# A change to a kernel

A Trainium2 kernel in Tile. Each change is traced through the code before it is run; then its result is given, and at the end why.

## The inputs

From the reference program:

~~~python
kernel_name = 'mk_gnn_preln_d1_gnn_r8_0cdbfd'
_drawn_inputs = setup_inputs
def setup_inputs(seed: int=0):
    np.random.seed(seed)
    _w = jnp.asarray
    def _rec_inputs():
        import jax
        import jax.numpy as jnp
        _gk = jax.random.key(seed)
        x = -0.0008691 + 1 * jax.random.normal(jax.random.fold_in(_gk, 1), (6250, 128), jnp.float32)
        _s = jax.random.randint(jax.random.fold_in(_gk, 2), (100000,), 0, 6250, jnp.int32)
        _d = jax.random.randint(jax.random.fold_in(_gk, 3), (100000,), 0, 6250, jnp.int32)
        _loop = jnp.arange(6250, dtype=jnp.int32)
        src = jnp.concatenate([_s, _d, _loop])
        dst = jnp.concatenate([_d, _s, _loop])
        _o = jnp.argsort(dst, stable=True)
        src = src[_o]
        dst = dst[_o]
        return (x, src, dst)
    x, src, dst = _rec_inputs()
    def _L0_gnn_setup():
        import jax, jax.numpy as jnp
        import numpy as np
        N_NODES = 1250
        N_EDGES = 80000
        IN_CH = 128
        OUT_CH = 128
        key = jax.random.key(seed)
        k1, k2, k3, k4 = jax.random.split(key, 4)
        x = jax.random.normal(k1, (N_NODES, IN_CH), dtype=jnp.float32)
        edge_index = jax.random.randint(k2, (2, N_EDGES), 0, N_NODES, dtype=jnp.int64)
        bound = 1.0 / np.sqrt(2 * IN_CH)
        W = jax.random.uniform(k3, (OUT_CH, 2 * IN_CH), dtype=jnp.float32, minval=-bound, maxval=bound)
        b = jax.random.uniform(k4, (OUT_CH,), dtype=jnp.float32, minval=-bound, maxval=bound)
        return {'x': x, 'W': W, 'b': b, 'edge_index': edge_index}
    _L0_gnn_all = _L0_gnn_setup()
    _L0_gnn_in = {k: v for k, v in _L0_gnn_all.items() if k in ('W', 'b')}
    del _L0_gnn_all
    return {'x': x, 'src': src, 'dst': dst, 'L0_gnn_W': _L0_gnn_in['W'], 'L0_gnn_b': _L0_gnn_in['b']}
def setup_inputs(seed=0):
    import zlib
    import numpy as np
    out = dict(_drawn_inputs(seed))
    spreads = {}
    factors = {}
    for name, (base, spread) in spreads.items():
        noise = np.random.default_rng([zlib.crc32(name.encode()), seed]).standard_normal(out[name].shape)
        drawn = base * np.exp(spread * noise) if base else spread * noise
        out[name] = jnp.asarray(drawn.astype(out[name].dtype))
    for name, factor in factors.items():
        out[name] = (out[name] * factor).astype(out[name].dtype)
    return out
~~~

## The kernel

This version passes the check below. Parts that the changes do not touch are left out, as marked.

~~~python
import math
from contextlib import ExitStack
import concourse.bass as bass
import concourse.tile as tile
from concourse import mybir
from concourse.masks import make_identity
F32 = mybir.dt.float32
BF16 = mybir.dt.bfloat16
I32 = mybir.dt.int32
I16 = mybir.dt.int16
F16 = mybir.dt.float16
F32R = mybir.dt.float32r
AF = mybir.ActivationFunctionType
ALU = mybir.AluOpType
PSUM = bass.MemoryType.PSUM
DRAM = bass.MemoryType.DRAM
P = 128
FMAX = float.fromhex("0x1.fffffep+127")
BMAX = float.fromhex("0x1p+125")
BIG = 1.0e38
EPS = 1e-5
MAGIC = 12582912.0
L = 125
LD = 49
WIN = 1792
REST = 512
SH = 43
U = 8
GB = 6
TL = 10
def divisor_near(n, target, most):
    return min((d for d in range(1, most + 1) if n % d == 0), key=lambda d: abs(d - target))
def gnn_kernel(tc, x, src, dst, W, b, out):
    nc = tc.nc
    N, C = x.shape
    E = src.shape[0]
    Q = N // L
    assert C == P and Q * L == N and Q <= 50 and P * LD >= N and E >= WIN
    SB = divisor_near(E, max(math.isqrt(E), 1 + E // 400), 2048)
    NB = E // SB
    assert NB <= 512
    W2 = WIN
    NBLK = W2 // P
    assert W2 % P == 0
    NS = REST
    NG = NS // U
    assert NS % U == 0
    GQ = 10
    KF = 64 + Q
    LASTD = N - (P - 1) * LD
    SPLIT = ((0, L // 16 * 16), (L // 16 * 16, L))
    V = nc.vector
    G_ = nc.gpsimd
    A_ = nc.scalar
    T_ = nc.tensor
    def at(ap, offset, pattern):
        return bass.AP(tensor=ap.tensor, offset=ap.offset + offset, ap=pattern)
    def gather(o, table, idx):
        G_.indirect_dma_start(out=o, out_offset=None, in_=table,
                              in_offset=bass.IndirectOffsetOnAxis(ap=idx, axis=0))
    with ExitStack() as ctx:
        const = ctx.enter_context(tc.tile_pool(name="const", bufs=1))
        dram = ctx.enter_context(tc.tile_pool(name="dram", bufs=1, space=DRAM))
        Bt = dram.tile([N, C], F32, name="Bt")
        At = dram.tile([N, C], F32, name="At")
        SelD = dram.tile([KF, Q, L + 1], F16, name="SelD")
        M = dram.tile([P * NS, C], F32, name="M")
        M_v = M.rearrange("(p k) c -> p k c", k=NS)
        bad = const.tile([1, 1], I32, name="bad")
        ident = const.tile([P, P], F32, name="ident")
        with ExitStack() as body:
            body.enter_context(tc.manual_schedule())
            keep = body.enter_context(tc.tile_pool(name="keep", bufs=1))
            rows = body.enter_context(tc.tile_pool(name="rows", bufs=GB))
            identb = keep.tile([P, P], BF16, name="identb")
            Bp = keep.tile([L + 1, 2, Q, C], F32R, name="Bp")
            Sel = keep.tile([KF, Q, L + 1], F16, name="Sel")
            TQ = keep.tile([P, P * NBLK], BF16, name="TQ")
            TD = keep.tile([P, P * NBLK], BF16, name="TD")
            TV = keep.tile([P, P * NBLK], BF16, name="TV")
            Vf = [keep.tile([KF, TL * LD], F16, name=f"Vf{i}") for i in range(2)]
            vbias = keep.tile([Q, 3], F32, name="vbias")
            ridx = keep.tile([P, REST], I32, name="ridx")
            sdl = keep.tile([P, NS], F32, name="sdl")
            slim = keep.tile([P, NS], F32, name="slim")
            badc = keep.tile([P, 16], F32, name="badc")
            ones = keep.tile([P, P], F32, name="ones")
            nbias = keep.tile([P, LD + 1], F32, name="nbias")
            ends = keep.tile([P, LD + 1], F32, name="ends")
            last_e = keep.tile([P, LD], I32, name="last_e")
            limp = keep.tile([P, LD], F32, name="limp")
            rowbase = keep.tile([P, 1], F32, name="rowbase")
            R48 = keep.tile([P, LD % U, C], F32, name="R48")
            Gt = [None] * NG
            state = {"gathered": 0, "ran": 0, "prev": None}
            def gather_group():
                i = state["gathered"]
                state["gathered"] = i + 1
                G = rows.tile([P, U, C], F32, name="G")
                Gt[i] = G
                for j in range(U):
                    k = i * U + j
                    gather(G[:, j], Bt[:, :], ridx[:, k:k + 1])
            def stream_step():
# ... lines 105 to 109 left out
                G = Gt[i]
# ... lines 111 to 117 left out
            def extract(d):
                g, j = divmod(d, U)
                if j == 0:
                    Rt.append(rows.tile([P, U, C], F32, name="G") if g < LD // U else R48)
                gather(Rt[g][:, j], M[:, :], last_e[:, d:d + 1])
            def limit(d):
                g, j = divmod(d, U)
                G_.tensor_scalar(Rt[g][:, j], Rt[g][:, j], limp[:, d:d + 1], None, op0=ALU.min)
            tiles = [(l0, min(TL, P - l0)) for l0 in range(0, P, TL)]
            cols = [nl * LD for _, nl in tiles]
            hotx = ExitStack()
            oneh, hots = {}, []
            def onehots(t):
                if t >= len(tiles):
                    return []
                l0, nl = tiles[t]
                m = nl * NBLK
                s = slice(l0 * NBLK, l0 * NBLK + m)
                oq = hots[t % 2].tile([P, Q, NBLK * TL], BF16, name="OHQ")
                od = hots[t % 2].tile([P, LD, NBLK * TL], BF16, name="OHD")
                oneh[t] = (oq, od)
                return [lambda a=a: V.tensor_scalar(oq[:, a, :m], TQ[:, s], float(a), None, op0=ALU.is_equal)
                        for a in range(Q)] + \
                       [lambda a=a: V.scalar_tensor_tensor(od[:, a, :m], TD[:, s], float(a + 1), TV[:, s],
                                                           op0=ALU.is_equal, op1=ALU.mult) for a in range(LD)]
            def products(t, bank):
                if t >= len(tiles):
                    return []
                l0, nl = tiles[t]
                n = cols[t]
                st = {}
                f = Vf[t % 2]
                def mat(l, b_):
                    if l == 0 and b_ == 0:
                        st["v"] = bank()[:Q, :TL * LD]
                    oq, od = oneh[t]
                    c = l * NBLK + b_
                    T_.matmul(st["v"][:, l * LD:(l + 1) * LD], oq[:, :, c], od[:, :, c],
                              start=b_ == 0, stop=b_ == NBLK - 1)
                def rows_u():
                    A_.activation(f[:Q, :n], st["v"][:, :n], AF.Identity, bias=vbias[:, 0:1])
                def rows_t():
                    A_.activation(st["v"][:, :n], st["v"][:, :n], AF.Square, bias=vbias[:, 1:2])
                    A_.activation(f[64:64 + Q, :n], st["v"][:, :n], AF.Identity, scale=0.5, bias=vbias[:, 2:3])
                return [lambda l=l, b_=b_: mat(l, b_) for l in range(nl) for b_ in range(NBLK)] + [rows_u, rows_t]
            with ExitStack() as pre:
                pool = pre.enter_context(tc.tile_pool(name="pre", bufs=1))
                cmp_ = ExitStack()
                work = cmp_.enter_context(tc.tile_pool(name="work", bufs=3, side="right"))
                ps_d = pre.enter_context(tc.tile_pool(name="ps_d", bufs=1, space=PSUM))
                ps_t = pre.enter_context(tc.tile_pool(name="ps_t", bufs=1, space=PSUM))
                ps_m = pre.enter_context(tc.tile_pool(name="ps_m", bufs=3, space=PSUM))
                dup = ps_d.tile([P, W2], F32, name="dup")
                lasts_i = pool.tile([1, NB], I32, name="lasts_i")
# ... lines 172 to 177 left out
                def load_x(g, engines):
                    n = min(U, Q - g * U)
                    if g not in xg:
                        xg[g] = rows.tile([P, U, C], F32, name="G") if n == U else pool.tile([P, n, C], F32, name="xt")
                    for e, (p0, p1) in zip(engines, SPLIT):
                        e.dma_start(xg[g][p0:p1, :n], x_q[p0:p1, g * U:g * U + n])
                load_x(0, (nc.sync, A_))
                w_sb = pool.tile([P, 2 * C], F32, name="w_sb")
                A_.dma_start(w_sb, W)
                load_x(1, (nc.sync, A_))
                b_sb = pool.tile([1, C], F32, name="b_sb")
                A_.dma_start(b_sb, at(b, 0, [[C, 1], [1, C]]))
                load_x(2, (nc.sync, A_))
                thr = pool.tile([P, 1], F32, name="thr")
# ... lines 192 to 194 left out
                eps = pool.tile([L, 1], F32, name="eps")
# ... lines 196 to 198 left out
                negid = pool.tile([P, P], F32R, name="negid")
                V.tensor_scalar_mul(negid, ident, -1.0)
                onesb = pool.tile([3, P], BF16, name="onesb")
                V.memset(onesb, 1.0)
                rr = pool.tile([KF, L + 1], F32, name="rr")
                part = pool.tile([KF, 1], F32, name="part")
                on = pool.tile([KF, 2], F32, name="on")
                r64 = pool.tile([KF, L + 1], F32, name="r64")
                cm = pool.tile([KF, L + 1], F16, name="cm")
                G_.iota(rr, pattern=[[1, L + 1]], base=-63, channel_multiplier=0, allow_small_or_imprecise_dtypes=True)
                dg = pool.tile([Q, 2, L + 1], F16, name="dg")
# ... lines 210 to 215 left out
                lasts_f = pool.tile([1, NB], F32, name="lasts_f")
                V.tensor_copy(lasts_f, lasts_i)
                p = ps_m.tile([P, 512], F32, name="pm")
                T_.matmul(p[:, :NB], ones[:1, :], lasts_f, start=True, stop=True)
                junk = pool.tile([P, WIN], BF16, name="junk")
                below = pool.tile([P, 1], F32, name="below")
                below_i = pool.tile([P, 1], I32, name="below_i")
                within = pool.tile([P, 1], F32, name="within")
                begin = pool.tile([P, 1], F32, name="begin")
                begin_i = pool.tile([P, 1], I32, name="begin_i")
# ... lines 226 to 228 left out
                dwin = pool.tile([P, WIN], I32, name="dwin")
                swin = pool.tile([P, WIN], I32, name="swin")
                blk = swin[:, :SB]
                gather(blk, dst.rearrange("(b s) -> b s", s=SB), below_i[:, 0:1])
                kk = pool.tile([P, REST], F32, name="kk")
                stats = pool.tile([L, Q, 6], F32, name="stats")
                mv = pool.tile([L, Q, 2], F32, name="mv")
                rstd = pool.tile([L, Q], F32, name="rstd")
                nmr = pool.tile([L, Q], F32, name="nmr")
                def moments(g):
                    for q in range(g * U, min(g * U + U, Q)):
                        V.bn_stats(stats[:, q], xg[g][:L, q % U])
                    for q in range(g * U, min(g * U + U, Q)):
                        V.bn_aggr(mv[:, q], stats[:, q])
                def group(g):
                    return slice(g * U, min(g * U + U, Q))
                def scales_a(g):
                    A_.activation(rstd[:, group(g)], mv[:, group(g), 1], AF.Sqrt, bias=eps)
                def scales_b(g):
                    r = rstd[:, group(g)]
                    V.reciprocal(r, r)
                    V.scalar_tensor_tensor(nmr[:, group(g)], mv[:, group(g), 0], -1.0, r, op0=ALU.mult, op1=ALU.mult)
                w12 = pool.tile([P, C], F32, name="w12")
# ... lines 252 to 262 left out
                bb = pool.tile([1, 3, C], BF16, name="bb")
                bl = pool.tile([1, C], F32, name="bl")
                b3 = pool.tile([3, 2, C], BF16, name="b3")
# ... lines 266 to 271 left out
                qa = pool.tile([P, W2], F32, name="qa")
# ... lines 273 to 280 left out
                for g in (3, 4, 5, 6):
                    xg[g] = rows.tile([P, U, C], F32, name="G") if g < 6 else pool.tile([P, Q % U, C], F32, name="xt")
# ... lines 283 to 287 left out
                pb = ps_m.tile([P, 512], F32, name="pm")
                T_.matmul(pb[:1, :P], begin, ident, start=True, stop=True)
                bs = pool.tile([1, 2 * P - 1], F32, name="bs")
                wT = pool.tile([P, 2 * C], F32, name="wT")
                p = ps_m.tile([P, 512], F32, name="pm")
                T_.transpose(p[:, :C], w_sb[:, C:], ident)
                T_.transpose(p[:, C:2 * C], w12, ident)
                scales_b(0)
                moments(1)
                V.tensor_copy(bs[:, :P], pb[:1, :P])
                A_.copy(wT, p[:, :2 * C])
                scales_a(1)
                G_.memset(Sel.rearrange("p q m -> p (q m)").bitcast(F32), 0.0)
                G_.memset(Bp_last[1], 0.0)
                G_.iota(kk, pattern=[[1, REST]], base=1, channel_multiplier=0, allow_small_or_imprecise_dtypes=True)
                for v in Vf:
                    G_.memset(v, 1.0)
                G_.iota(nbias, pattern=[[-2, LD + 1]], base=-1, channel_multiplier=0,
                        allow_small_or_imprecise_dtypes=True)
                G_.iota(rowbase, pattern=[[1, 1]], base=0, channel_multiplier=NS, allow_small_or_imprecise_dtypes=True)
                for i, v in enumerate((62.0, 61.5, -0.125)):
                    G_.memset(vbias[:, i:i + 1], v)
                nc.sync.dma_start(SelD, Sel)
                for i, k in enumerate((0, 64)):
                    nc.sync.dma_start(at(SelD, k * Q * (L + 1), [[(Q + 1) * (L + 1), Q], [1, L + 1]]), dg[:, i])
                for q in range(2):
# ... lines 314 to 317 left out
                dlc = pool.tile([P, WIN], BF16, name="dlc")
                q16 = pool.tile([P, W2], BF16, name="q16")
                KA = work.tile([P, 64 + W2], I16, name="KA", bufs=1)
                KB = work.tile([P, 64 + W2], I16, name="KB", bufs=1)
                first = pool.tile([P, W2], BF16, name="first")
                val = pool.tile([P, W2], BF16, name="val")
                csum = pool.tile([P, W2], F16, name="csum")
                nres = pool.tile([P, 1], F32, name="nres")
                todo = []
                filler = todo.append
                def pop(n=1):
                    for _ in range(min(n, len(todo))):
                        todo.pop(0)()
# ... lines 331 to 336 left out
                filler(lambda: V.memset(KB[:, :64], -1.0))
                filler(lambda: V.scalar_tensor_tensor(KA[:, 64:], dlc, 64.0, q16, op0=ALU.mult, op1=ALU.add))
                filler(lambda: V.tensor_copy(KB[:, 64:], KA[:, 63:63 + W2]))
                def count(e, s):
                    for c0 in range(0, W2, 512):
                        c1 = min(c0 + 512, W2)
                        T_.matmul(dup[:, c0:c1], identb, e[:, c0:c1], start=s == 1, stop=s == SH + 1)
                def shift(s):
                    e = work.tile([P, W2], BF16, name="eq")
                    i1 = KB[:, 65 - s:65 - s + W2] if s % 2 else KA[:, 64 - s:64 - s + W2]
                    V.tensor_tensor(e, KA[:, 64:], i1, ALU.is_equal)
                    count(e, s)
                def deep():
                    s = SH + 1
                    e = work.tile([P, W2], BF16, name="eq")
                    V.memset(e[:, :s], 0.0)
                    V.tensor_tensor(e[:, s:], dlc[:, s:], dlc[:, :W2 - s], ALU.is_equal)
                    count(e, s)
                for s in range(1, SH + 1):
                    filler(lambda s=s: shift(s))
                filler(deep)
                filler(cmp_.close)
                first_hots = []
                def some_hots(n):
                    if not hots:
                        hots.append(hotx.enter_context(tc.tile_pool(name="hot0", bufs=1, side="right",
                                                                    reuse_waits="tile")))
                        first_hots.extend(onehots(0))
                    for f in first_hots[:n]:
                        first_hots.pop(0)()
                for n in range(0, Q, 10):
                    filler(lambda: some_hots(10))
                def turned(s, t, b0):
                    t_v = t.rearrange("p (l b) -> p b l", b=NBLK)
                    g = min(4, NBLK - b0)
                    pt = ps_m.tile([P, 4, P], BF16, name="ptb", tag="pm")
                    for j in range(g):
                        T_.transpose(pt[:, j], s[:, (b0 + j) * P:(b0 + j + 1) * P], identb)
                    A_.copy(t_v[:, b0:b0 + g], pt[:, :g])
                filler(lambda: V.scalar_tensor_tensor(junk[:, 1:], dlf[:, 1:], 1.0, dlf[:, :WIN - 1], op0=ALU.mult,
                                                      op1=ALU.is_lt, accum_out=badc[:, 0:1]))
                filler(lambda: V.scalar_tensor_tensor(junk[:, 1:], dlf[:, 1:], -1.0, dlf[:, :WIN - 1], op0=ALU.add,
                                                      op1=ALU.is_gt, accum_out=badc[:, 2:3]))
                res = junk
                pk = dwin
# ... lines 382 to 386 left out
                filler(lambda: V.tensor_tensor(res, val, first, ALU.subtract))
                filler(lambda: V.scalar_tensor_tensor(qa, q16, float(-L), swin, op0=ALU.mult, op1=ALU.add))
                filler(lambda: V.scalar_tensor_tensor(val, qa, float(-L), first, op0=ALU.add, op1=ALU.mult))
                for b0 in range(0, NBLK, 4):
                    filler(lambda b0=b0: turned(val, TV, b0))
                for n in range(0, LD, 7):
                    filler(lambda: some_hots(7))
                filler(lambda: V.tensor_scalar(first, res, -1.0, 1.0, op0=ALU.mult, op1=ALU.add))
                filler(lambda: V.tensor_tensor_scan(csum, first, first, 0.0, op0=ALU.add, op1=ALU.max))
                filler(lambda: V.scalar_tensor_tensor(pk, dlc, 8192.0, swin, op0=ALU.mult, op1=ALU.add))
                filler(lambda: V.tensor_tensor(sh_, csum, res, ALU.mult))
                filler(lambda: V.tensor_scalar(sh_, sh_, 19, None, op0=ALU.logical_shift_left))
                filler(lambda: V.tensor_tensor(pk, pk, sh_, ALU.bitwise_or))
                def move(i):
                    n = W2 - (1 << i)
                    V.tensor_scalar(sh_[:, :n], pk[:, 1 << i:], 1 << (19 + i), None, op0=ALU.bitwise_and)
                    V.copy_predicated(pk[:, :n], sh_[:, :n], pk[:, 1 << i:])
                for i in range(11):
                    filler(lambda i=i: move(i))
                def spread():
                    V.tensor_scalar(ridx, pk[:, :REST], 8191, None, op0=ALU.bitwise_and)
                    V.tensor_scalar(nres, csum[:, W2 - 1:W2], -1.0, float(W2), op0=ALU.mult, op1=ALU.add)
                    V.tensor_scalar(sh_[:, :REST], pk[:, :REST], 13, 63, op0=ALU.logical_shift_right,
                                    op1=ALU.bitwise_and)
                    V.tensor_scalar(kk, kk, nres, 63.0, op0=ALU.is_gt, op1=ALU.mult)
                    V.tensor_tensor(sdl, sh_[:, :REST], kk, ALU.max)
                    s = slim[:, 1:NS]
                    V.tensor_tensor(s, sdl[:, 1:NS], sdl[:, :NS - 1], ALU.is_equal)
                    V.tensor_scalar(s, s, -0.5, FMAX, op0=ALU.add, op1=ALU.mult)
                filler(spread)
                ln = ExitStack()
                lw = ln.enter_context(tc.tile_pool(name="lw", bufs=3))
                st = {}
                pts = ps_t.tile([P, 2, 2, P], F32, name="pt")
                def norm(i, j):
                    q = 2 * i + j
                    if j == 0:
                        st["xn", i] = lw.tile([L, 2, C], F32, name="xn")
                        st["pt", i] = pts[:, i % 2]
                    A_.activation(st["xn", i][:, j], xg[q // U][:L, q % U], AF.Identity, scale=rstd[:, q:q + 1],
                                  bias=nmr[:, q:q + 1])
                def turn(i):
                    for j in range(2):
                        T_.transpose(st["pt", i][:, j, :L], st["xn", i][:, j], ident[:L, :L])
                def relu(i):
                    st["hT", i] = lw.tile([P, 2, P], F32, name="hT")
                    A_.activation(st["hT", i][:, :, :L], st["pt", i][:, :, :L], AF.Relu)
                def weigh(i, j):
                    if j == 0:
                        st["pm", i] = ps_m.tile([P, 2, 2 * C], F32, name="pm")
                    pm = st["pm", i]
                    T_.matmul(pm[:L, j], st["hT", i][:, j, :L], wT, start=j == 0, stop=False, skip_group_check=True)
                    if j == 1:
                        T_.matmul(pm[:L, :, C:], onesb[:, :L], b3, start=False, stop=False, skip_group_check=True)
                def keep_all(i):
                    if i % 2 == 0:
                        st["ba", i // 2] = lw.tile([L, 4, 2 * C], F32, name="ba", bufs=2)
                    A_.copy(st["ba", i // 2][:, i % 2 * 2:i % 2 * 2 + 2], st["pm", i][:L])
                def piece(i, e):
                    A_.copy(Bp[:L, e, 2 * i:2 * i + 2], st["pm", i][:L, :, :C])
                def less(i, e):
                    T_.matmul(st["pm", i][:L, :, :C], negid[:L, :L], Bp[:L, e, 2 * i:2 * i + 2], start=False,
                              stop=True, skip_group_check=True)
                def store(i):
                    if i % 2 or i == NH - 1:
                        q0, q1 = i // 2 * 4, 2 * i + 2
                        for o, c in ((Bt_q, 0), (At_q, C)):
                            for p0, p1 in SPLIT:
                                nc.sync.dma_start(o[p0:p1, q0:q1], st["ba", i // 2][p0:p1, :q1 - q0, c:c + C])
                early = [(s, t, b0) for b0 in range(0, NBLK, 4) for s, t in ((q16, TQ), (dlc, TD))]
                NH = Q // 2
                for i in range(NH + 2):
# ... lines 459 to 484 left out
                    if new:
                        turn(i)
                    for a in early[:1 if i >= 4 else 0]:
                        turned(*early.pop(0))
                pop(len(todo))
                bank0 = ps_m.tile([P, 512], F32, name="pm")
                for f in products(0, lambda: bank0):
                    f()
                ln.close()
                while state["gathered"] < 2:
                    gather_group()
                V.tensor_scalar(badc[:, 1:2], nres, float(REST), None, op0=ALU.is_gt)
                V.tensor_tensor(bs[:, P:], bs[:, 1:P], bs[:, :P - 1], ALU.subtract)
                V.tensor_scalar(junk[:1, :P - 1], bs[:, P:], float(WIN), None, op0=ALU.is_ge, op1=ALU.add,
                                accum_out=badc[:1, 3:4])
                V.tensor_scalar(badc[:1, 4:5], bs[:, P - 1:P], float(E - WIN), None, op0=ALU.is_lt)
                V.tensor_scalar(badc[:1, 6:7], bs[:, 0:1], 0.0, None, op0=ALU.is_gt)
                V.tensor_scalar(badc[:1, 8:9], lasts_f[:, NB - 1:NB], float(N - 1), None, op0=ALU.is_lt)
                for c, t, n, v in ((5, nmr, Q, float.fromhex("0x1p10")), (7, w_sb, 2 * C, float.fromhex("0x1p90")), (9, b_sb, C, float.fromhex("0x1p90"))):
# ... lines 504 to 507 left out
                    for a in (o, o2):
                        V.tensor_scalar(a, a, -1.0, float(n), op0=ALU.mult, op1=ALU.add)
            with ExitStack() as main:
                accp = main.enter_context(tc.tile_pool(name="accp", bufs=1, reuse_waits="tile"))
                acc = accp.tile([P, P * LD], F32, name="acc")
                hots.append(hotx.enter_context(tc.tile_pool(name="hot1", bufs=1, side="right", reuse_waits="tile")))
                mid = ExitStack()
                ohp = mid.enter_context(tc.tile_pool(name="ohp", bufs=2, reuse_waits="tile"))
                two = mid.enter_context(tc.tile_pool(name="two", bufs=2, reuse_waits="tile"))
                ps_z = mid.enter_context(tc.tile_pool(name="ps_z", bufs=3, space=PSUM, reuse_waits="tile"))
                ps_s = mid.enter_context(tc.tile_pool(name="ps_s", bufs=2, space=PSUM, reuse_waits="tile"))
                ps_v = mid.enter_context(tc.tile_pool(name="ps_v", bufs=1, space=PSUM, reuse_waits="tile"))
                pairs = [(t, i) for t in range(len(tiles)) for i in range(0, Q, 2)]
                NP_ = Q // 2
                def z_and_onehot(t, i):
                    n = cols[t]
                    oh = ohp.tile([L + 1, 2, 512], F32R, name="oh")
                    for j in range(2):
                        z = ps_z.tile([L + 1, 512], F32, name="z")
                        T_.matmul(z[:, :n], Sel[:, i + j], Vf[t % 2][:, :n], start=True, stop=True)
                        A_.activation(oh[:, j, :n], z[:, :n], AF.Relu)
                    return oh
                def some(fs, left):
                    for f in fs[:-(-len(fs) // max(left, 1))]:
                        fs.pop(0)()
                def sign(c):
                    dump = two.tile([P, NS], BF16, name="dump", bufs=1)
                    A_.activation(dump, sdl, AF.Sign, scale=2.0, bias=nbias[:, c:c + 1], accum_out=ends[:, c:c + 1])
                oh = z_and_onehot(*pairs[0])
                soon, hot_fs, mats = onehots(1), [], []
                taken = limited = 0
                xa = None
                acc2 = None
                for k, (t, i) in enumerate(pairs):
                    n = cols[t]
                    left = NP_ - i // 2
                    if i == 0:
                        acc2 = two.tile([P, 2, 512], F32, name="acc2")
                        if t == len(tiles) - 1:
                            hotx.close()
                            fin = main.enter_context(tc.tile_pool(name="fin", bufs=3, side="right",
                                                                  reuse_waits="tile"))
                            xa = fin.tile([P, LD, C], F32, name="xa", bufs=1)
                            G_.memset(xa[96:, LASTD:], 0.0)
                            xo = fin.tile([P, LD, C], F32, name="xo", bufs=1)
                            G_.memset(xo[96:, LASTD:], 0.0)
                            for s, o in ((At, xa), (x, xo)):
                                for p0, p1, g in ((0, P - 16, LD), (P - 16, P - 1, LD), (P - 1, P, LASTD)):
                                    nc.sync.dma_start(o[p0:p1, :g],
                                                      at(s, p0 * LD * C, [[LD * C, p1 - p0], [1, g * C]]))
                        mats = products(t + 1, lambda: ps_v.tile([P, 512], F32, name="pv"))
                        if t:
                            hot_fs = onehots(t + 2)
                    if t == 0 and i == 20:
                        hot_fs = onehots(2)
                    if t or not soon:
                        some(mats, left - 2)
                    nxt = z_and_onehot(*pairs[k + 1]) if k + 1 < len(pairs) else None
                    ps = ps_s.tile([P, 2, 512], F32, name="ps")
                    for j in range(2):
                        for e in range(2):
                            T_.matmul(ps[:, j, :n], Bp[:, e, i + j], oh[:, j, :n], start=e == 0, stop=e == 1)
                    if i == 0:
                        V.tensor_copy(acc2[:, :, :n], ps[:, :, :n])
                    else:
                        V.tensor_tensor(acc2[:, :, :n], acc2[:, :, :n], ps[:, :, :n], ALU.max)
# ... lines 574 to 578 left out
                    if state["ran"] == NS:
                        for d in range(taken, min(taken + 2, LD)):
                            extract(d)
                        taken = min(taken + 2, LD)
                        while limited < (taken - U if taken < LD else LD):
                            limit(limited)
                            limited += 1
                    if xa is not None and i >= 24 and (i - 24) // 2 * 4 < LD:
                        d = (i - 24) // 2 * 4
                        ds_ = slice(d, min(d + 4, LD))
                        G_.tensor_tensor(xa[:, ds_], xa[:, ds_], xo[:, ds_], ALU.add)
                    some(soon, 10 - i // 2)
                    some(hot_fs, left)
                    oh = nxt
                    if i == Q - 2:
                        c0 = tiles[t][0] * LD
                        V.tensor_tensor(acc[:, c0:c0 + n], acc2[:, 0, :n], acc2[:, 1, :n], ALU.max)
                    if t == 1:
                        sign(i)
                        sign(i + 1)
                    if t == 3 and i == 0:
                        V.tensor_scalar(ends, ends, -0.5, 0.5 * NS, op0=ALU.mult, op1=ALU.add)
                        V.tensor_tensor(limp, ends[:, 1:], ends[:, :LD], ALU.is_gt)
                        V.tensor_scalar(limp, limp, -0.5, FMAX, op0=ALU.add, op1=ALU.mult)
# ... lines 603 to 606 left out
                ps_f = main.enter_context(tc.tile_pool(name="ps_f", bufs=4, space=PSUM, reuse_waits="tile"))
                p = ps_f.tile([P, 4, P], F32, name="pf")
                T_.matmul(p[:1, 0, :16], ones[:, :1], badc, start=True, stop=True)
                acc_v = acc.rearrange("c (p d) -> c d p", d=LD)
                for d0 in range(0, LD, U):
                    g = min(U, LD - d0)
                    o = fin.tile([P, U, C], F32, name="o", bufs=2)
                    for j0 in range(0, g, 4):
                        j1 = min(j0 + 4, g)
                        pf = ps_f.tile([P, 4, P], F32, name="pf")
# ... lines 617 to 619 left out
                    if d0 == 0:
                        bsum = fin.tile([1, 1], F32, name="bsum", bufs=1)
# ... lines 622 to 631 left out
        EB = divisor_near(E, P, P)
        beyond = nc.values_load(bad[0:1, 0:1], min_val=0, max_val=1 << 24)
        with tc.If(beyond > 0):
            with tc.tile_pool(name="any", bufs=1) as pool, tc.tile_pool(name="any2", bufs=2) as work, \
                    tc.tile_pool(name="ps_a", bufs=2, space=PSUM) as ps_a:
                BT = pool.tile([P, N], F32, name="BT")
                best = pool.tile([P, N], F32, name="best")
                V.memset(best, -FMAX)
                for n in range(Q):
                    t = work.tile([L, C], F32, name="t")
                    nc.sync.dma_start(t, Bt[n * L:(n + 1) * L, :])
                    p = ps_a.tile([P, P], F32, name="pa")
                    T_.transpose(p[:, :L], t, ident[:L, :L])
                    V.tensor_copy(BT[:, n * L:(n + 1) * L], p[:, :L])
                sd = pool.tile([1, 2, EB], I32, name="sd")
# ... lines 647 to 654 left out
                for n in range(Q):
                    R = work.tile([L, C], F32, name="R")
                    a = work.tile([L, C], F32, name="a")
                    xo = work.tile([L, C], F32, name="xo")
                    none = work.tile([L, C], F32, name="none")
                    mask = work.tile([L, C], I32, name="mask")
                    nc.sync.dma_start(a, At[n * L:(n + 1) * L, :])
                    nc.sync.dma_start(xo, x[n * L:(n + 1) * L, :])
                    p = ps_a.tile([P, P], F32, name="pa")
# ... lines 664 to 670 left out
_INS = ["x", "src", "dst", "L0_gnn_W", "L0_gnn_b"]
def kernel(**inputs):
# ... lines 673 to 677 left out
    for name in _INS:
        a = np.ascontiguousarray(inputs[name])
        arrays[f"in_{name}"] = a
        args.append(nc.dram_tensor(f"in_{name}", a.shape, mybir.dt.from_np(a.dtype), kind="ExternalInput").ap())
    args.append(nc.dram_tensor("out_x", inputs["x"].shape, F32, kind="ExternalOutput").ap())
# ... lines 683 to 687 left out
~~~

## The check

Each version is built for the chip and then run in the instruction-level simulator with its race detector on. The run must end, and the outputs must be finite and agree with the reference within bounds. A version can fail by a data race, a semaphore race, a deadlock, NaN or inf, wrong values, a read of memory that it has not written, or a refusal by the build. The simulator fills memory that was never written with NaN and refuses most reads of bytes that still belong to an earlier tile. Tile gives a tile its slot at its first write; tiles of one tag take their slots in the order in which the code first writes them, while other ready work may be reordered; a deadlock over slots is found when the kernel is built. The race detector takes semaphore waits and drains, with what follows from them, as order. Queue order serves between TensorE's matmuls and transposes, except in the row-tile case below; on another engine it does not order a compute instruction's write after an earlier compute instruction's read, whatever the distance. It also counts as data races, when nothing orders them, two engines on one PSUM bank and 32-partition quadrant, reads included; two matmuls from different row tiles of one tiling mode into one bank and quadrant; and two Pool instructions in which different Q7 cores both read or both write the same 16 partitions, the cores being counted from each operand's start partition. A wait on an engine's compute instruction covers its earlier compute instructions. Most reads of SBUF or PSUM bytes last written under another tensor's name are refused, padding included.

## Change 1, to the kernel above

~~~diff
--- before.py
+++ after.py
@@ -28,6 +28,7 @@
 U = 8
 GB = 6
 TL = 10
+NEAR = 4
 def divisor_near(n, target, most):
     return min((d for d in range(1, most + 1) if n % d == 0), key=lambda d: abs(d - target))
 def gnn_kernel(tc, x, src, dst, W, b, out):
@@ -45,7 +46,12 @@
     NS = REST
     NG = NS // U
     assert NS % U == 0
-    GQ = 10
+    lo = [max(0, b * P * N // E - NEAR) for b in range(NBLK)]
+    hi = [min(LD - 1, (b + 1) * P * N // E + NEAR) for b in range(NBLK)]
+    within_ = [[b for b in range(NBLK) if lo[b] <= d <= hi[b]] for d in range(LD)]
+    NBM = max(len(w) for w in within_)
+    assert all(w and w == list(range(w[0], w[-1] + 1)) for w in within_)
+    assert all(w[0] >= v[0] for v, w in zip(within_, within_[1:]))
     KF = 64 + Q
     LASTD = N - (P - 1) * LD
     SPLIT = ((0, L // 16 * 16), (L // 16 * 16, L))
@@ -75,11 +81,13 @@
             identb = keep.tile([P, P], BF16, name="identb")
             Bp = keep.tile([L + 1, 2, Q, C], F32R, name="Bp")
             Sel = keep.tile([KF, Q, L + 1], F16, name="Sel")
-            TQ = keep.tile([P, P * NBLK], BF16, name="TQ")
-            TD = keep.tile([P, P * NBLK], BF16, name="TD")
-            TV = keep.tile([P, P * NBLK], BF16, name="TV")
+            TQ = keep.tile([P, NBLK, P], BF16, name="TQ")
+            TD = keep.tile([P, NBLK, P], BF16, name="TD")
+            TV = keep.tile([P, NBLK, P], BF16, name="TV")
             Vf = [keep.tile([KF, TL * LD], F16, name=f"Vf{i}") for i in range(2)]
             vbias = keep.tile([Q, 3], F32, name="vbias")
+            sbias = keep.tile([P, Q], F32, name="sbias")
+            Diff = keep.tile([P, P], F32, name="Diff")
             ridx = keep.tile([P, REST], I32, name="ridx")
             sdl = keep.tile([P, NS], F32, name="sdl")
             slim = keep.tile([P, NS], F32, name="slim")
@@ -129,37 +137,59 @@
             oneh, hots = {}, []
             def onehots(t):
                 if t >= len(tiles):
-                    return []
+                    return [], []
                 l0, nl = tiles[t]
-                m = nl * NBLK
-                s = slice(l0 * NBLK, l0 * NBLK + m)
-                oq = hots[t % 2].tile([P, Q, NBLK * TL], BF16, name="OHQ")
-                od = hots[t % 2].tile([P, LD, NBLK * TL], BF16, name="OHD")
+                h = hots[t % 2]
+                oq = h.tile([P, Q + 1, NBLK, TL], BF16, name="OHQ")
+                od = h.tile([P, (LD - 1) * NBM * TL + NBLK * TL], BF16, name="OHD")
                 oneh[t] = (oq, od)
-                return [lambda a=a: V.tensor_scalar(oq[:, a, :m], TQ[:, s], float(a), None, op0=ALU.is_equal)
-                        for a in range(Q)] + \
-                       [lambda a=a: V.scalar_tensor_tensor(od[:, a, :m], TD[:, s], float(a + 1), TV[:, s],
-                                                           op0=ALU.is_equal, op1=ALU.mult) for a in range(LD)]
+                ls = slice(l0, l0 + nl)
+                def ends_():
+                    for a, f in ((0, 1.0), (Q, -1.0)):
+                        G_.memset(oq[:, a], f)
+                def sgn(a):
+                    A_.activation(oq[:, a, :, :nl], TQ[:, :, ls], AF.Sign, scale=2.0, bias=sbias[:, a:a + 1])
+                def val_of(d):
+                    bs_ = slice(within_[d][0], within_[d][-1] + 1)
+                    o = od[:, d * NBM * TL:d * NBM * TL + NBLK * TL].rearrange("p (b l) -> p b l", l=TL)
+                    V.scalar_tensor_tensor(o[:, bs_, :nl], TD[:, bs_, ls], float(d + 1), TV[:, bs_, ls],
+                                           op0=ALU.is_equal, op1=ALU.mult)
+                if t < 2:
+                    ends_()
+                return [lambda a=a: sgn(a) for a in range(1, Q)], [lambda d=d: val_of(d) for d in range(LD)]
             def products(t, bank):
                 if t >= len(tiles):
                     return []
                 l0, nl = tiles[t]
                 n = cols[t]
+                m = n // 2
                 st = {}
                 f = Vf[t % 2]
-                def mat(l, b_):
-                    if l == 0 and b_ == 0:
-                        st["v"] = bank()[:Q, :TL * LD]
+                def mat(k, b_, odd):
+                    if k == 0 and b_ == 0 and not odd:
+                        st["v"] = bank()
                     oq, od = oneh[t]
-                    c = l * NBLK + b_
-                    T_.matmul(st["v"][:, l * LD:(l + 1) * LD], oq[:, :, c], od[:, :, c],
-                              start=b_ == 0, stop=b_ == NBLK - 1)
+                    l = 2 * k + odd
+                    w = hi[b_] - lo[b_] + 1
+                    o = st["v"][64 * odd:64 * odd + Q + 1, k * LD + lo[b_]:k * LD + hi[b_] + 1]
+                    r = at(od, lo[b_] * NBM * TL + b_ * TL + l, [list(od.ap[0]), [NBM * TL, w]])
+                    T_.matmul(o, oq[:, :, b_, l], r, start=k == 0 and b_ == 0, stop=b_ == NBLK - 1,
+                              skip_group_check=True)
+                def out_():
+                    st["s"] = hots[t % 2].tile([P, TL // 2 * LD], F32, name="vs")
+                    for r in (0, 64):
+                        A_.copy(st["s"][r:r + Q + 1, :m], st["v"][r:r + Q + 1, :m])
+                def diff():
+                    for j, r in enumerate((0, 64)):
+                        T_.matmul(st["v"][:, j * m:j * m + m], Diff[r:r + Q + 1], st["s"][r:r + Q + 1, :m],
+                                  start=True, stop=True)
                 def rows_u():
-                    A_.activation(f[:Q, :n], st["v"][:, :n], AF.Identity, bias=vbias[:, 0:1])
+                    A_.activation(f[:Q, :n], st["v"][:Q, :n], AF.Identity, bias=vbias[:, 0:1])
                 def rows_t():
-                    A_.activation(st["v"][:, :n], st["v"][:, :n], AF.Square, bias=vbias[:, 1:2])
-                    A_.activation(f[64:64 + Q, :n], st["v"][:, :n], AF.Identity, scale=0.5, bias=vbias[:, 2:3])
-                return [lambda l=l, b_=b_: mat(l, b_) for l in range(nl) for b_ in range(NBLK)] + [rows_u, rows_t]
+                    A_.activation(st["v"][:Q, :n], st["v"][:Q, :n], AF.Square, bias=vbias[:, 1:2])
+                    A_.activation(f[64:64 + Q, :n], st["v"][:Q, :n], AF.Identity, scale=0.5, bias=vbias[:, 2:3])
+                return [lambda k=k, b_=b_, o=o: mat(k, b_, o) for k in range(nl // 2) for b_ in range(NBLK)
+                        for o in (0, 1)], [out_, diff, rows_u, rows_t]
             with ExitStack() as pre:
                 pool = pre.enter_context(tc.tile_pool(name="pre", bufs=1))
                 cmp_ = ExitStack()
@@ -297,11 +327,21 @@
                 V.tensor_copy(bs[:, :P], pb[:1, :P])
                 A_.copy(wT, p[:, :2 * C])
                 scales_a(1)
+                LOb = work.tile([P, W2], BF16, name="LOb", bufs=1)
+                HIb = work.tile([P, W2], BF16, name="HIb", bufs=1)
                 G_.memset(Sel.rearrange("p q m -> p (q m)").bitcast(F32), 0.0)
                 G_.memset(Bp_last[1], 0.0)
                 G_.iota(kk, pattern=[[1, REST]], base=1, channel_multiplier=0, allow_small_or_imprecise_dtypes=True)
                 for v in Vf:
                     G_.memset(v, 1.0)
+                G_.iota(sbias, pattern=[[-2, Q]], base=1, channel_multiplier=0, allow_small_or_imprecise_dtypes=True)
+                G_.memset(Diff, 0.0)
+                for k, f in ((0, 0.5), (1, -0.5), (64, 0.5), (65, -0.5)):
+                    G_.affine_select(out=Diff[:, :Q], in_=Diff[:, :Q], compare_op=ALU.not_equal, fill=f, base=-k,
+                                     pattern=[[-1, Q]], channel_multiplier=1)
+                for b in range(NBLK):
+                    G_.memset(LOb[:, b * P:(b + 1) * P], float(lo[b] + 1))
+                    G_.memset(HIb[:, b * P:(b + 1) * P], float(hi[b] + 1))
                 G_.iota(nbias, pattern=[[-2, LD + 1]], base=-1, channel_multiplier=0,
                         allow_small_or_imprecise_dtypes=True)
                 G_.iota(rowbase, pattern=[[1, 1]], base=0, channel_multiplier=NS, allow_small_or_imprecise_dtypes=True)
@@ -340,7 +380,7 @@
                 def count(e, s):
                     for c0 in range(0, W2, 512):
                         c1 = min(c0 + 512, W2)
-                        T_.matmul(dup[:, c0:c1], identb, e[:, c0:c1], start=s == 1, stop=s == SH + 1)
+                        T_.matmul(dup[:, c0:c1], identb, e[:, c0:c1], start=s == 1, stop=s == SH + 3)
                 def shift(s):
                     e = work.tile([P, W2], BF16, name="eq")
                     i1 = KB[:, 65 - s:65 - s + W2] if s % 2 else KA[:, 64 - s:64 - s + W2]
@@ -352,27 +392,32 @@
                     V.memset(e[:, :s], 0.0)
                     V.tensor_tensor(e[:, s:], dlc[:, s:], dlc[:, :W2 - s], ALU.is_equal)
                     count(e, s)
+                def off(bound, op, s):
+                    e = work.tile([P, W2], BF16, name="eq")
+                    V.tensor_tensor(e, dlc, bound, op)
+                    count(e, s)
                 for s in range(1, SH + 1):
                     filler(lambda s=s: shift(s))
                 filler(deep)
+                filler(lambda: off(LOb, ALU.is_lt, SH + 2))
+                filler(lambda: off(HIb, ALU.is_gt, SH + 3))
                 filler(cmp_.close)
                 first_hots = []
-                def some_hots(n):
+                def some_hots(which, n):
                     if not hots:
                         hots.append(hotx.enter_context(tc.tile_pool(name="hot0", bufs=1, side="right",
                                                                     reuse_waits="tile")))
                         first_hots.extend(onehots(0))
-                    for f in first_hots[:n]:
-                        first_hots.pop(0)()
+                    for f in first_hots[which][:n]:
+                        first_hots[which].pop(0)()
                 for n in range(0, Q, 10):
-                    filler(lambda: some_hots(10))
+                    filler(lambda: some_hots(0, 10))
                 def turned(s, t, b0):
-                    t_v = t.rearrange("p (l b) -> p b l", b=NBLK)
                     g = min(4, NBLK - b0)
                     pt = ps_m.tile([P, 4, P], BF16, name="ptb", tag="pm")
                     for j in range(g):
                         T_.transpose(pt[:, j], s[:, (b0 + j) * P:(b0 + j + 1) * P], identb)
-                    A_.copy(t_v[:, b0:b0 + g], pt[:, :g])
+                    A_.copy(t[:, b0:b0 + g], pt[:, :g])
                 filler(lambda: V.scalar_tensor_tensor(junk[:, 1:], dlf[:, 1:], 1.0, dlf[:, :WIN - 1], op0=ALU.mult,
                                                       op1=ALU.is_lt, accum_out=badc[:, 0:1]))
                 filler(lambda: V.scalar_tensor_tensor(junk[:, 1:], dlf[:, 1:], -1.0, dlf[:, :WIN - 1], op0=ALU.add,
@@ -390,7 +435,7 @@
                 for b0 in range(0, NBLK, 4):
                     filler(lambda b0=b0: turned(val, TV, b0))
                 for n in range(0, LD, 7):
-                    filler(lambda: some_hots(7))
+                    filler(lambda: some_hots(1, 7))
                 filler(lambda: V.tensor_scalar(first, res, -1.0, 1.0, op0=ALU.mult, op1=ALU.add))
                 filler(lambda: V.tensor_tensor_scan(csum, first, first, 0.0, op0=ALU.add, op1=ALU.max))
                 filler(lambda: V.scalar_tensor_tensor(pk, dlc, 8192.0, swin, op0=ALU.mult, op1=ALU.add))
@@ -488,8 +533,9 @@
                         turned(*early.pop(0))
                 pop(len(todo))
                 bank0 = ps_m.tile([P, 512], F32, name="pm")
-                for f in products(0, lambda: bank0):
-                    f()
+                for fs in products(0, lambda: bank0):
+                    for f in fs:
+                        f()
                 ln.close()
                 while state["gathered"] < 2:
                     gather_group()
@@ -512,7 +558,7 @@
                 acc = accp.tile([P, P * LD], F32, name="acc")
                 hots.append(hotx.enter_context(tc.tile_pool(name="hot1", bufs=1, side="right", reuse_waits="tile")))
                 mid = ExitStack()
-                ohp = mid.enter_context(tc.tile_pool(name="ohp", bufs=2, reuse_waits="tile"))
+                ohp = mid.enter_context(tc.tile_pool(name="ohp", bufs=3, reuse_waits="tile"))
                 two = mid.enter_context(tc.tile_pool(name="two", bufs=2, reuse_waits="tile"))
                 ps_z = mid.enter_context(tc.tile_pool(name="ps_z", bufs=3, space=PSUM, reuse_waits="tile"))
                 ps_s = mid.enter_context(tc.tile_pool(name="ps_s", bufs=2, space=PSUM, reuse_waits="tile"))
@@ -534,8 +580,11 @@
                     dump = two.tile([P, NS], BF16, name="dump", bufs=1)
                     A_.activation(dump, sdl, AF.Sign, scale=2.0, bias=nbias[:, c:c + 1], accum_out=ends[:, c:c + 1])
                 oh = z_and_onehot(*pairs[0])
-                soon, hot_fs, mats = onehots(1), [], []
+                soon, hot_fs = list(onehots(1)), [[], []]
+                mats, rest = [], []
                 taken = limited = 0
+                XG = 13
+                adds = []
                 xa = None
                 acc2 = None
                 for k, (t, i) in enumerate(pairs):
@@ -549,20 +598,19 @@
                                                                   reuse_waits="tile"))
                             xa = fin.tile([P, LD, C], F32, name="xa", bufs=1)
                             G_.memset(xa[96:, LASTD:], 0.0)
-                            xo = fin.tile([P, LD, C], F32, name="xo", bufs=1)
-                            G_.memset(xo[96:, LASTD:], 0.0)
-                            for s, o in ((At, xa), (x, xo)):
-                                for p0, p1, g in ((0, P - 16, LD), (P - 16, P - 1, LD), (P - 1, P, LASTD)):
-                                    nc.sync.dma_start(o[p0:p1, :g],
-                                                      at(s, p0 * LD * C, [[LD * C, p1 - p0], [1, g * C]]))
-                        mats = products(t + 1, lambda: ps_v.tile([P, 512], F32, name="pv"))
+                            for p0, p1, g in ((0, P - 16, LD), (P - 16, P - 1, LD), (P - 1, P, LASTD)):
+                                nc.sync.dma_start(xa[p0:p1, :g], at(At, p0 * LD * C, [[LD * C, p1 - p0], [1, g * C]]))
+                        new_products = products(t + 1, lambda: ps_v.tile([P, 512], F32, name="pv"))
+                        mats, rest = new_products or ([], [])
                         if t:
-                            hot_fs = onehots(t + 2)
+                            hot_fs = list(onehots(t + 2))
                     if t == 0 and i == 20:
-                        hot_fs = onehots(2)
-                    if t or not soon:
-                        some(mats, left - 2)
+                        hot_fs = list(onehots(2))
+                    if t or not (soon[0] or soon[1]):
+                        some(mats, left - 4)
                     nxt = z_and_onehot(*pairs[k + 1]) if k + 1 < len(pairs) else None
+                    for f in rest[:1 if not mats and rest else 0]:
+                        rest.pop(0)()
                     ps = ps_s.tile([P, 2, 512], F32, name="ps")
                     for j in range(2):
                         for e in range(2):
@@ -583,16 +631,30 @@
                         while limited < (taken - U if taken < LD else LD):
                             limit(limited)
                             limited += 1
-                    if xa is not None and i >= 24 and (i - 24) // 2 * 4 < LD:
-                        d = (i - 24) // 2 * 4
-                        ds_ = slice(d, min(d + 4, LD))
-                        G_.tensor_tensor(xa[:, ds_], xa[:, ds_], xo[:, ds_], ALU.add)
-                    some(soon, 10 - i // 2)
-                    some(hot_fs, left)
+                    if xa is not None and i >= 16 and (i - 16) % 8 == 0 and (i - 16) // 8 * XG < LD:
+                        d0 = (i - 16) // 8 * XG
+                        d1 = min(d0 + XG, LD)
+                        xo = fin.tile([P, XG, C], F32, name="xo", bufs=2)
+                        if d1 > LASTD:
+                            G_.memset(xo[96:], 0.0)
+                        for p0, p1, g in ((0, P - 16, d1), (P - 16, P - 1, d1), (P - 1, P, min(d1, LASTD))):
+                            if g > d0:
+                                nc.sync.dma_start(xo[p0:p1, :g - d0],
+                                                  at(x, (p0 * LD + d0) * C, [[LD * C, p1 - p0], [1, (g - d0) * C]]))
+                        adds.append((d0, d1, xo))
+                    if adds and (i - 16) % 8 == 6:
+                        d0, d1, xo = adds.pop(0)
+                        G_.tensor_tensor(xa[:, d0:d1], xa[:, d0:d1], xo[:, :d1 - d0], ALU.add)
+                    for fs in soon:
+                        some(fs, 10 - i // 2)
+                    for fs in hot_fs:
+                        some(fs, left)
                     oh = nxt
                     if i == Q - 2:
                         c0 = tiles[t][0] * LD
-                        V.tensor_tensor(acc[:, c0:c0 + n], acc2[:, 0, :n], acc2[:, 1, :n], ALU.max)
+                        V.tensor_tensor(acc[:, c0:c0 + n].rearrange("p (k two d) -> p two k d", two=2, d=LD),
+                                        *(acc2[:, j, :n].rearrange("p (two k d) -> p two k d", two=2, d=LD)
+                                          for j in range(2)), ALU.max)
                     if t == 1:
                         sign(i)
                         sign(i + 1)
~~~

### Trace

1. Hunks in order.
- `NEAR`, `lo`, `hi`, `within_`, `NBM`: build-time lists and two asserts.
- `TQ/TD/TV` become [P, NBLK, P]; new `sbias`, `Diff` in `keep`.
- `onehots`: `oq` [P,51,14,10] by ScalarE Sign and Pool memset; `od` packed, by VectorE.
- `products`: `mat` into PSUM partitions 0.. and 64..; new `out_`, `diff`, tile `vs`.
- `LOb`, `HIb` in `work`; fills of `sbias`, `Diff`.
- `count` stop at SH+3; `off` adds two rounds into `dup`.
- `some_hots(which, n)`, `turned` copy layout, first `products` loop.
- `ohp` bufs 2 to 3; `soon`, `hot_fs`, `mats`, `rest` split.
- `xo` in chunks of 13, bufs=2; `acc` write permuted.

2. Constants. N=6250, E=206250, N/E=1/33, NBLK=14, Q=50. b*128//33 for b=0..14: 0,3,7,11,15,19,23,27,31,34,38,42,46,50,54.
lo = 0,0,3,7,11,15,19,23,27,30,34,38,42,46.
hi = 7,11,15,19,23,27,31,35,38,42,46,48,48,48.
d=7: b 0..3, four blocks. d=11: b 1..4. d=42: b 9..12. d=46: b 10..13. No d reaches five, so NBM=4. The ranges are contiguous with rising starts; both asserts hold.

3. `od` layout. Size 48*40+140=2060. `val_of(d)` writes at 40d+10b+l for b in `within_[d]`. The highest for d is 40d+10(w0+3)+9; the lowest for d+1 is 40d+40+10w0', with w0'>=w0. No two d overlap. `mat` reads `lo[b_]*40 + b_*10 + l` with step 40, count w: cells (d,b_) with lo<=d<=hi, exactly those written. Last cell: 1920+130+9=2059, inside.

4. `oq` ends. `ends_()` runs only `if t < 2`. `onehots(2)` calls `h.tile(..., name="OHQ")` again, a new tile in the slot of tile 0 (bufs=1). `sgn` covers `range(1, Q)`, slices 1..49. `mat` reads `oq[:, :, b_, l]`, all 51 slices. For t>=2 slices 0 and 50 are never written under the new tile, so they still belong to the earlier one. That read is refused. It comes in `products(2)`, issued at t=1 of the main loop. Anything failing in `products(0)` or `products(1)` comes earlier.

5. `mat` accumulation for t=0. `start=k == 0 and b_ == 0` holds for odd=0 and odd=1. Odd=0 writes partitions 0..50 (quadrants 0,1), odd=1 writes 64..114 (quadrants 2,3). Does the second start wipe the first group's bits? The Trainium skill, "PSUM — Partial Sum Buffer", states that the first matmul clears bits over the bank only on the quadrants it writes, and that later matmuls overwrite where a bit is clear and add where it is set. The groups are in disjoint quadrants. b_=0 writes columns 0..7; b_=1 adds on 0..7 and overwrites 8..11; k=1 starts at column 49 with clear bits. Step 2 shows every d in 0..48 is covered. All these matmuls contract over 128 rows, one row tile. Highest column is 4*49+48=244; sound.

6. `out_`. n=490, m=245. ScalarE copies partitions 0..50 and 64..114, columns :245, all written in step 5. `vs` is a new tile each time, and `diff` reads the same two ranges of it. The `reuse` of `hots[t % 2]` is legal at t=0 since `some_hots` has opened hot0. Nothing unwritten is read.

7. `diff`. Two matmuls, back to back:
- j=0: output `st["v"][:, 0:245]`, operands `Diff[0:51]`, `st["s"][0:51, :m]`.
- j=1: output `st["v"][:, 245:490]`, operands `Diff[64:115]`, `st["s"][64:115, :m]`.
Contraction is 51 rows, starting at partition 0 and at partition 64. The Trainium skill, "TensorE: Matmul & The Clock Gate", states that the row tile follows the start partition of the operands and that matmuls in different row groups run concurrently. So these are row tiles 0 and 64 of one shape. `Diff` has 128 columns, so both write all 128 partitions, all four quadrants. `st["v"]` is `bank0`, [P,512] fp32, 2048 bytes, one bank; columns 0..489 lie in it.

8. What orders j=1 after j=0? j=0 waits on the copies. j=1 waits on its copy (r=64) and on ScalarE's reads of the bank; neither follows from the completion of j=0. No instruction, wait or drain stands between them in the loop. That leaves TensorE queue order, which the check does not accept across row tiles. The PSUM page named in step 5 warns that different row tiles may not write one bank at once and that software must synchronise them, disjoint columns included. Two matmuls from different row tiles into one bank and quadrant are thus unordered: a data race, first at `products(0, lambda: bank0)` in the `pre` block, on every schedule.

9. Values of `diff`, briefly. Both use `start=True`; the second clears bits only, data stays. `sbias[a]` = 1-2a gives sign(2q+1-2a), +1 for q>=a, never zero. `Diff` has 0.5 at p=j and -0.5 at p=j+1, and again at 64+j, 65+j; half of (s_j - s_{j+1}) is the one-hot of q=j, with ends +1 and -1. In rows 0..50 the k=64 fills need j=p-64<0, none. In rows 64..114 the k=0 fills need j>=63, beyond `:Q`. The arithmetic matches the old one-hots.

10. Earlier failures? `Diff` gets `G_.memset(Diff, 0.0)` before the four `affine_select`, in place from partition 0, each core on its own partitions. `sbias` is written by iota before `sgn`. `LOb`/`HIb` are fully memset in 14 blocks, then read by `off` before `cmp_.close`. `dup` starts at s=1 and stops at SH+3=46, the last round. `turned` writes `t[:, b0:b0+g]` for b0=0,4,8,12, all 14 blocks. `some_hots(0,10)` five times covers 49 calls; `some_hots(1,7)` seven times covers 49. Whether `TQ`,`TD` are turned before these fillers pop depends on loop lines that are left out.

11. Space. Each hot pool falls from (50+49)*140*2=27720 bytes to 14280+4120+980=19380. Additions: `LOb`,`HIb` 7168, `Diff` 512, `sbias` 200, one `oh` slot 4096; `xo` falls from 25088 to 13312. The total cannot be formed from the printed lines; PSUM pools are unchanged.

12. Main loop lists. `some(mats, left - 4)` empties `mats` by left=5; `rest` pops at left 5,4,3,2, before `z_and_onehot` of the next tile at left=1. At t=0 `soon` empties by i=18. `xo` chunks at i=16,24,32,40 cover 0..13..26..39..49, adds at i=22,30,38,46. LASTD=27, so chunks three and four get the memset of `xo[96:]`. The `acc` view maps (two,k,d) to l=2k+two, as `diff` laid it out; n=392 for the last tile divides by 98.

13. Weighing. Two faults follow from the printed lines. The row-tile pair in `diff` (steps 7-8) is met in `products(0)`, before the main loop. The stale read of `oq` slices 0 and 50 (step 4) comes only at `products(2)`, and would be the failure should the builder place a wait between the two matmuls. A refusal for space is possible but not shown. The forecast is a data race on the PSUM bank in `diff`.

Verdict before the run: it fails with a data race (chance of passing: 4 in 100).

### Result

The version failed with a data race.

~~~text
PsumBankConflict: PSUM bank conflict (core 0): PE WRITE(pm_1373) and the earlier PE WRITE(pm_1373) both use PSUM bank 7, partitions 0-31, and nothing orders them: the earlier instruction is PE instruction #912 and engine PE is only synchronized with PE instructions through #911. PSUM collision: two Tensor Engine matmuls from different row tiles (stationary operands at SBUF partitions 0 and 64, tiling mode 64x128) write the same PSUM bank quadrant (partitions 0-127 and 0-127) without ordering. The PE array runs different row tiles of one tiling mode concurrently; on trn2 this is NRT error 1004 (PSUM_COLLISION) at 4 or more fp32 columns per matmul and silently wrong sums at 1-2 columns.
Prior Instruction I-1517 :  PE Matmult wait:S[Activation_49]>=221 out=[dt.float32@pm_1373_set:[[512, 128], [1, 245]]] in=[dt.float32@vs_1514_set:[[245, 51], [1, 245]], dt.float32@Diff_84_set:[[128, 51], [1, 128]]] start_tensor_calc=True stop_tensor_calc=True tile_size=(64, 128) tile_position=(0, 0) 
Current Instruction I-1518 :  PE Matmult out=[dt.float32@pm_1373_set+245:[[512, 128], [1, 245]]] in=[dt.float32@vs_1514_set+15680:[[245, 51], [1, 245]], dt.float32@Diff_84_set+8192:[[128, 51], [1, 128]]] start_tensor_calc=True stop_tensor_calc=True tile_size=(64, 128) tile_position=(64, 0)  update:S[PE_49]+=2
~~~

## Trying a fix

Steps 7 and 8 found this fault: I-1517 and I-1518 are the j=0 and j=1 matmuls of `diff`, reading `Diff` and `vs` at partitions 0 and 64 into columns 0 and 245 of `pm_1373`, bank 7, tiling mode 64x128. The patch also mends the unwritten `oq` ends of step 4.

~~~diff
--- before.py
+++ after.py
@@ -88,5 +88,5 @@
             vbias = keep.tile([Q, 3], F32, name="vbias")
             sbias = keep.tile([P, Q], F32, name="sbias")
-            Diff = keep.tile([P, P], F32, name="Diff")
+            Diff = keep.tile([P, 2, 64], F32, name="Diff")
             ridx = keep.tile([P, REST], I32, name="ridx")
             sdl = keep.tile([P, NS], F32, name="sdl")
@@ -155,6 +155,5 @@
                     V.scalar_tensor_tensor(o[:, bs_, :nl], TD[:, bs_, ls], float(d + 1), TV[:, bs_, ls],
                                            op0=ALU.is_equal, op1=ALU.mult)
-                if t < 2:
-                    ends_()
+                ends_()
                 return [lambda a=a: sgn(a) for a in range(1, Q)], [lambda d=d: val_of(d) for d in range(LD)]
             def products(t, bank):
@@ -178,9 +177,10 @@
                 def out_():
                     st["s"] = hots[t % 2].tile([P, TL // 2 * LD], F32, name="vs")
+                    V.memset(st["s"][32:64, :m], 0.0)
                     for r in (0, 64):
                         A_.copy(st["s"][r:r + Q + 1, :m], st["v"][r:r + Q + 1, :m])
                 def diff():
-                    for j, r in enumerate((0, 64)):
-                        T_.matmul(st["v"][:, j * m:j * m + m], Diff[r:r + Q + 1], st["s"][r:r + Q + 1, :m],
+                    for j in range(2):
+                        T_.matmul(st["v"][:64, j * m:j * m + m], Diff[:64 + Q + 1, j], st["s"][:64 + Q + 1, :m],
                                   start=True, stop=True)
                 def rows_u():
@@ -338,6 +338,6 @@
                 G_.memset(Diff, 0.0)
                 for k, f in ((0, 0.5), (1, -0.5), (64, 0.5), (65, -0.5)):
-                    G_.affine_select(out=Diff[:, :Q], in_=Diff[:, :Q], compare_op=ALU.not_equal, fill=f, base=-k,
-                                     pattern=[[-1, Q]], channel_multiplier=1)
+                    G_.affine_select(out=Diff[:, k // 64, :Q], in_=Diff[:, k // 64, :Q], compare_op=ALU.not_equal,
+                                     fill=f, base=-k, pattern=[[-1, Q]], channel_multiplier=1)
                 for b in range(NBLK):
                     G_.memset(LOb[:, b * P:(b + 1) * P], float(lo[b] + 1))
~~~

Both matmuls now contract over rows 0 to 114, one row tile, so queue order serves. Zero rows in each half of `Diff` drop the other group; the memset makes rows 51 to 63 of `vs` finite before the copies. `Diff` keeps its 512 bytes. Every new `oq` gets its ends. The risk is a later fault that the first hid, in the `xo` chunks or the residual count of the left-out lines; passing is more likely than not. Chance of passing: 73 in 100.

The patched version passed the check.

The run confirms that with both matmuls contracting over rows 0 to 114, in one row tile, the bank conflict is gone and no later check fails; it was not on a chip. The patch cures the fault and adds no wait between the pair. It gives up the change's filling of the `oq` ends only for `t < 2`, and adds one VectorE memset per tile. The `ends_()` hunk was not tested alone.

## Why change 1 failed

The deciding rule, from the Trainium skill, "PSUM — Partial Sum Buffer", is that different row tiles may not write one bank at the same time, and software must synchronise them. The kernel before the change had no `diff`: its `mat` matmuls contract over all 128 rows, in one row tile, where queue order serves.

A chip would be harmed: that page reports error 1004 at 4 or more fp32 columns, and these write 245 (not run on a chip).

The trace in hindsight. Steps 7 and 8 decided it, with the right pair, bank and cause. One detail of step 8, "j=1 waits on its copy (r=64)", does not match the message: I-1518 carries no wait; the only one is on I-1517. The result settles step 13's doubts: the builder placed no wait between the matmuls, and the build did not refuse for space. Step 10 left the turning of `TQ` and `TD` to left-out lines. The second fault, step 4's unwritten `oq` slices 0 and 50, was never reached by a run; the patched version does not have it, since `ends_()` fills every new `oq`.

To carry over. Where a change adds matmuls whose operands start at different SBUF partitions (here 0 and 64, 51 rows each), check whether they write the same PSUM bank and quadrant with no wait or drain to order them: disjoint columns and TensorE queue order do not separate different row tiles of one tiling mode.
